# A change to a kernel

A Trainium2 kernel in raw Bass. Each change is traced through the code before it is run; then its result is given, and at the end why.

## The inputs

The reference program's inputs, by name, type and shape:

~~~text
x: float32 [2, 256, 512]
ctx_4096: float32 [2, 512, 512]
L0_attn_norm_w: float32 [512]
L0_attn_in_proj_w: float32 [18560, 512]
L0_attn_conv_w: float32 [10240, 4]
L0_attn_conv_b: float32 [10240]
L0_attn_dt_bias: float32 [128]
L0_attn_A_log: float32 [128]
L0_attn_Dp: float32 [128]
L0_attn_gnorm_w: float32 [8192]
L0_attn_out_proj_w: float32 [512, 8192]
L0_xattn_Wq: float32 [512, 512]
L0_xattn_Wk: float32 [512, 128]
L0_xattn_Wv: float32 [512, 128]
L0_xattn_Wo: float32 [512, 512]
L0_ffn_gate_w: float32 [513, 3]
L0_ffn_gate_b: float32 [3]
L0_ffn_w1: float32 [3, 512, 512]
L0_ffn_b1: float32 [3, 512]
L0_ffn_w2: float32 [3, 512, 512]
L0_ffn_b2: float32 [3, 512]
~~~

## The kernel

This version passes the check below. Parts that the changes do not touch are left out, as marked.

~~~python
from contextlib import ExitStack
import concourse.bass as bass
from concourse import mybir
ALU = mybir.AluOpType
ACT = mybir.ActivationFunctionType
AX = mybir.AxisListType
F32 = mybir.dt.float32
BF16 = mybir.dt.bfloat16
F32R = mybir.dt.float32r
P = 128
NB, SEQ, D = 2, 256, 512
T = NB * SEQ
TT = T // P
KD = D // P
HEADS, HD, GROUPS, NST = 128, 64, 8, 128
DIN = HEADS * HD
TILES = DIN // P
U = TILES // GROUPS
HG = HEADS // GROUPS
KC = 4
GCH = DIN // GROUPS
EPS = 1e-5
EB = SEQ
CS = 512
CT = NB * CS
AH, KVH, AD = 32, 8, 16
REP = AH // KVH
KVW = KVH * AD
SCALE = AD ** -0.5
NE = 3
VIS = int(SEQ * 0.3)
SEL_B = 35
# ... lines 33 to 39 stand in the diff
        early = EarlyInputs(nc, ctx)
        ssm_block(nc, A, x_acc, early)
        attention_ffn_block(nc, A, x_acc, early)
class EarlyInputs:
    def __init__(self, nc, ctx):
        self.space = ctx.enter_context(nc.sbuf_tensor("early_space", [P, HG * T], F32))
        self.loaded = ctx.enter_context(nc.semaphore("early_loaded"))
        at = 0
        def place(width):
            nonlocal at
            part = self.space[:, at:at + KD * width].rearrange("p (k o) -> p k o", k=KD)
# ... lines 51 to 53 left out
def ssm_block(nc, A, x_acc, early):
    acs_pos = nc.dram_tensor("acs_pos", [3, HEADS, T], BF16).ap()
    acs_neg = nc.dram_tensor("acs_neg", [3, HEADS, T], BF16).ap()
    exp_acs = nc.dram_tensor("exp_acs", [HEADS, NB, P], F32).ap()
    with ExitStack() as ctx:
        def sb(name, shape, dt=F32):
            return ctx.enter_context(nc.sbuf_tensor(name, shape, dt))
        def sem(name):
            return ctx.enter_context(nc.semaphore(name))
# ... lines 63 to 65 left out
        tr_ps = bank("tr_ps")
        dif_ps = [bank("dif_ps0"), bank("dif_ps1")]
        y_ps = bank("y_ps")
        st_ps = bank("st_ps")
        off_ps = bank("off_ps")
        dif_ring = [dif_ps[0], dif_ps[1], y_ps, off_ps]
        out_ps = [dif_ps[0], dif_ps[1], tr_ps, st_ps]
        ident = sb("ident", [P, P])
        causal = sb("causal", [P, P])
        ones = sb("ones", [P, P])
        norm_w = sb("norm_w", [P, KD])
        conv_w = sb("conv_w", [P, TILES + 2 * GROUPS, KC])
        conv_b = sb("conv_b", [P, TILES + 2 * GROUPS])
        d_skip = sb("d_skip", [P, TILES])
        gnorm = sb("gnorm", [P, TILES])
        dt_bias = sb("dt_bias", [P, 1])
        a_log = sb("a_log", [P, 1])
# ... lines 83 to 89 stand in the diff
        w_hi = sb("w_hi", [P, WR, KD, P], F32R)
        w_lo = sb("w_lo", [P, WR, KD, P], F32R)
        wo_raw = sb("wo_raw", [P, 2, 2, D])
        wo_hi = sb("wo_hi", [P, U, D], F32R)
        wo_lo = sb("wo_lo", [P, U, D], F32R)
        dif_l = sb("dif_l", [P, HG // 4, T], BF16)
        dif_r = sb("dif_r", [P, HG // 4, T], BF16)
# ... lines 97 to 111 stand in the diff
        y_lo = sb("y_lo", [P, U, T], F32R)
        sq_sum = sb("sq_sum", [P, T])
        mean_sq = sb("mean_sq", [P, TT])
        rstd_g = sb("rstd_g", [P, TT])
        minus_half = sb("minus_half", [P, 8])
        ss = sb("ss", [P, TT])
        rs = sb("rs", [P, TT])
        lead = sb("lead", [P, 8])
        lead_act = sb("lead_act", [P, 2])
        bn6 = sb("bn6", [P, TT, 6])
        mv = sb("mv", [P, TT, 2])
        a_neg = sb("a_neg", [P, 1])
        a_exp = sb("a_exp", [P, 1])
        sq = bT
        x_norm = m_mat[:, 0:4, :]
        dt_u = m_mat[:, 4, :]
        dt_abs = m_mat[:, 5, :]
        dt_e = m_mat[:, 6, :]
        dt_den = m_mat[:, 7, :]
        dt_z = m_mat[:, 8, :]
        dt_z2 = m_mat[:, 9, :]
        dt_s = m_mat[:, 10, :]
        dtT = m_mat[:, 11, :]
        acs = m_mat[:, 12, :]
        rest = m_mat[:, 13, :]
        decT = m_mat[:, 14, 0:NB * P]
        eT = m_mat[:, 14, NB * P:2 * NB * P]
        aT = m_mat[:, 15, :]
        rest2 = y_tmp[:, 1, :]
        sq_junk = y_tmp[:, 0, :]
        w_dt = gate[:, 0, :].rearrange("p (k o) -> p k o", k=KD)
        hT = [conv_acc[:, 0, :], conv_acc[:, 1, :], hid[:, 0, :], hid[:, 1, :]]
        x_tok = wo_raw[:].rearrange("p a b d -> p (a b) d")
        all_parts = m_mat[:, 0:3, :].rearrange("p k t -> p (k t)").bitcast(BF16).rearrange(
            "p (k t) -> p k t", k=6)
        parts, nparts = all_parts[:, 0:3, :], all_parts[:, 3:6, :]
        h_split = sem("h_split"); h_low = sem("h_low"); s_const = sem("s_const"); s_chan = sem("s_chan"); s_x = sem("s_x"); s_wdt = sem("s_wdt")
        w_loaded = [sem(f"w_loaded{i}") for i in range(WR)]
        w_hi_done = sem("w_hi_done"); w_lo_done = sem("w_lo_done")
        dif_loaded = sem("dif_loaded")
        e_loaded = [sem(f"e_loaded{i}") for i in range(2)]; wo_loaded = [sem(f"wo_loaded{i}") for i in range(2)]
# ... lines 153 to 164 stand in the diff
        rstd_ready = sem("rstd_ready"); out_ready = sem("out_ready"); out_added = sem("out_added")
        block = ctx.enter_context(nc.Block())
        HV = 2 * PAIRS
        def hid_half(u):
            return 2 + 2 * u
        def gate_half(u):
            return 3 + 2 * u
        @block.sync
        def _(sp):
            sp.dma_start(x_tok[:], A["x"]).then_inc(s_x, 16)
            for dst, src in ((ident, "ident"), (causal, "causal"), (norm_w, "norm_w"), (dt_bias, "dt_bias"),
                             (a_log, "a_log")):
                sp.dma_start(dst[:], A[src]).then_inc(s_const, 16)
# ... lines 178 to 181 left out
            def load_dif(g):
                for r in range(4):
                    for dst, src, row in ((dif_l, acs_neg, 3), (dif_r, acs_pos, 0)):
                        sp.dma_start(dst[32 * r + row:32 * r + row + 3],
                                     src[:, bass.ds(g * HG + r, HG // 4, 4), :]).then_inc(dif_loaded, 16)
            def load_e(g, q):
                for half in range(2):
                    src = exp_acs[bass.ds(g * HG + 4 * q + half, 2, 2)]
                    sp.dma_start(e_bc[half * HD:(half + 1) * HD, q % 2],
                                 src.unsqueeze(0).to_broadcast([HD, 2, NB, P])).then_inc(e_loaded[q % 2], 16)
            def load_wo(g, q):
                sp.dma_start(wo_raw[:, q % 2], A["w_out"][bass.ds(g * (U // 2) + q, 1)].rearrange(
# ... lines 194 to 200 stand in the diff
            load_wo(0, 0)
            load_wo(0, 1)
            sp.wait_ge(vec_step, V["parts"])
            sp.dma_start(acs_pos.rearrange("k h t -> h k t"), parts[:]).then_inc(scratch_out, 16)
            sp.dma_start(acs_neg.rearrange("k h t -> h k t"), nparts[:]).then_inc(scratch_out, 16)
            sp.wait_ge(act_step, S["eT"])
            sp.dma_start(exp_acs.rearrange("h b t -> h (b t)"), eT).then_inc(scratch_out, 16)
            sp.wait_ge(scratch_out, 48)
            sp.wait_ge(pool_step, 3)
            load_dif(0)
            load_e(0, 0)
# ... lines 212 to 221 left out
            def group(g, last):
                refill_w(g, 3)
                if not last:
                    sp.wait_ge(dif_ready, HG * g + HG)
# ... lines 226 to 246 left out
            sp.wait_ge(yd_ready, U * GROUPS)
            for name, dst in (("wk", early.wk), ("ctxT", early.ctxT), ("wv", early.wv), ("wq", early.wq)):
                sp.dma_start(dst, A[name]).then_inc(early.loaded, 16)
            sp.wait_ge(vec_step, V["ln"])
        @block.gpsimd
        def _(pool):
            nc.gpsimd.memset(dif_l[:], 1.0).then_inc(pool_step, 1)
            nc.gpsimd.memset(dif_r[:], 1.0).then_inc(pool_step, 1)
            nc.gpsimd.memset(minus_half[:], -0.5).then_inc(pool_step, 1)
            pool.wait_ge(pool_step, 3)
            pool.wait_ge(vec_step, V["ms"])
# ... lines 258 to 264 stand in the diff
                            dec_tok[:, :, bass.ds(g * HG + 2 * u + hh, 1)].to_broadcast([P, NB, HD]), ALU.mult)
                    ins.then_inc(hcd_done, 1)
                def gated_y(u):
                    pool.wait_ge(comb_done, U * g + u + 1 + 1)
                    late = y_tmp[:, u % 2, :].rearrange("p (b c t) -> p b c t", b=NB, c=2)[:, :, 1, :]
                    nc.gpsimd.tensor_tensor(late, late, off_tmp[:, u % 2], ALU.add).then_inc(y_added, 1)
                    pool.wait_ge(gate_done, U * g + u + 1 + 1)
                    pool.wait_ge(y_added, U * g + u + 1)
                    nc.gpsimd.tensor_tensor(y_tmp[:, u % 2, :], y_tmp[:, u % 2, :], gate[:, u % 2, :],
                                            ALU.mult).then_inc(gated, 1)
                def low_y(u):
# ... lines 276 to 282 left out
                    else:
                        nc.gpsimd.tensor_tensor(sq_sum[:].rearrange("p (c t) -> p c t", c=TT),
                                                sq[:].rearrange("p (c t) -> p c t", c=TT),
                                                ones[:].unsqueeze(1).to_broadcast([P, TT, P]), ALU.mult
# ... lines 287 to 302 left out
        def _(act):
# ... lines 304 to 308 left out
            act.wait_ge(s_const, 5 * 16)
            nc.scalar.activation(a_exp[:], a_log[:], ACT.Exp).then_inc(act_step, 1)
            act.wait_ge(pe_step, E["dt"])
            act.wait_ge(vec_step, V["u"])
            nc.scalar.activation(dt_abs, dt_u, ACT.Abs).then_inc(act_step, 1)
            act.wait_ge(act_step, 6)
            nc.scalar.activation(dt_e, dt_abs, ACT.Exp, scale=-1.0).then_inc(act_step, 1)
            act.wait_ge(vec_step, V["acs"])
            for b in range(NB):
                last = acs[:, b * EB + P - 1:b * EB + P]
                nc.scalar.activation(decT[:, b * P:(b + 1) * P], acs[:, b * EB:b * EB + P], ACT.Exp, bias=last,
# ... lines 320 to 326 stand in the diff
                act.wait_ge(vec_step, V["hT%d" % k])
                nc.scalar.copy(h_hi[:, k, :], hT[k]).then_inc(h_split, 1)
            def split_hi(g, n, ahead=0):
                j = n // 2
                act.wait_ge(w_loaded[j % WR], 16 * (PAIRS // WR * (g + ahead) + j // WR + 1))
                act.wait_ge(proj_ready, HV * (g + ahead) + n + 1)
                nc.scalar.copy(w_hi[:, n % WR].rearrange("p k o -> p (k o)"),
                               w_raw[:, j % WR, n % 2].rearrange("p k o -> p (k o)")).then_inc(w_hi_done, 1)
            act.wait_ge(vec_step, V["start"])
            for n in range(WR):
                split_hi(0, n)
            with act.Fori(0, GROUPS) as g:
                def tap(n, col, ps):
                    act.wait_ge(proj_ready, HV * g + (hid_half(n - 2) if n >= 2 else n) + 1 + WR)
                    act.wait_ge(hid_ready, (U + 2) * g + max(n - 1, 0) + 1)
# ... lines 342 to 350 stand in the diff
                def hid_tile(u):
                    act.wait_ge(comb_done, U * g + max(u - 1, 0) + 1)
                    silu(2 + u, hid[:, u % 2, :])
                def silu_gate(u):
                    act.wait_ge(proj_ready, HV * g + gate_half(u) + 1 + WR)
                    if u >= 2:
                        act.wait_ge(gated, U * g + u - 1)
# ... lines 358 to 367 stand in the diff
                    nc.scalar.activation(wo_hi[:, u, :], wo_raw[:, u // 2 % 2, u % 2, :], ACT.Copy,
                                         scale=gnorm[:, bass.ds(g * U + u, 1)]).then_inc(wo_hi_done, 1)
                def high_y(u):
                    act.wait_ge(gated, U * g + u + 1)
# ... lines 372 to 383 stand in the diff
                silu(1, cT[:])
                tap(2, bass.ds(g * U, 1), proj_ps[0])
                split_hi(g, gate_half(1))
                hid_tile(0)
# ... lines 388 to 395 stand in the diff
                        split_hi(g, 0, 1)
                    tap(2 + u, bass.ds(g * U + u, 1), proj_ps[0])
                    if u < U - 1:
                        split_hi(g, gate_half(u + 1))
                    else:
                        split_hi(g, 1, 1)
                    hid_tile(u)
                    if u >= 2:
# ... lines 404 to 413 stand in the diff
            n = [0]
            def step(ins, name=None, wait=True):
                n[0] += 1
                ins.then_inc(vec_step, 1)
                if name:
                    assert V[name] == n[0], (name, n[0])
                if wait:
                    dve.wait_ge(vec_step, n[0])
            step(nc.vector.memset(ones[:], 1.0))
            dve.wait_ge(act_step, 4)
# ... lines 424 to 449 left out
            for c in range(TT):
                step(nc.vector.tensor_tensor_scan(acs[:, c * P:(c + 1) * P], ones[:], aT[:, c * P:(c + 1) * P],
# ... lines 452 to 457 left out
            step(nc.vector.tensor_scalar(nparts[:], parts[:], -1.0, None, ALU.mult), "parts")
            dve.wait_ge(pe_step, E["dt_tr"])
            step(nc.vector.tensor_copy(dt_tok[:], tr_ps[:].rearrange("p (c h) -> p c h", c=TT)))
            dve.wait_ge(pe_step, E["dec_tr"])
            step(nc.vector.tensor_copy(dec_tok[:], st_ps[:, 0:NB * P].rearrange("p (b h) -> p b h", b=NB)), "start")
            nc.vector.memset(rstd_g[:], 0.0).then_inc(out_added, TT)
            for k, s in enumerate((conv_done, comb_done, ms_done, y_lo_done)):
                nc.vector.memset(lead[:, k:k + 1], 0.0).then_inc(s, 1)
            nc.vector.memset(lead[:, 6:7], 0.0).then_inc(proj_ready, WR)
            nc.vector.memset(lead[:, 7:8], 0.0).then_inc(sq_done, 1)
            for k in range(KD):
                dve.wait_ge(h_split, k + 1)
                nc.vector.tensor_tensor(h_lo[:, k, :], hT[k], h_hi[:, k, :].bitcast(F32), ALU.subtract
                                        ).then_inc(h_low, 1)
            def split_lo(g, n, ahead=0):
                dve.wait_ge(w_hi_done, HV * (g + ahead) + n + 1)
                nc.vector.tensor_tensor(w_lo[:, n % WR].rearrange("p k o -> p (k o)"),
                                        w_raw[:, n // 2 % WR, n % 2].rearrange("p k o -> p (k o)"),
                                        w_hi[:, n % WR].rearrange("p k o -> p (k o)").bitcast(F32), ALU.subtract
# ... lines 477 to 483 stand in the diff
                    acc = conv_acc[:, n % 2, :].rearrange("p (b t) -> p b t", b=NB)
                    src = ps[:].rearrange("p (b t) -> p b t", b=NB)
                    for k in range(1, KC):
                        ins = nc.vector.scalar_tensor_tensor(
                            acc[:, :, k:], src[:, :, :SEQ - k], conv_w[:, col, KC - 1 - k], acc[:, :, k:],
                            ALU.mult, ALU.add)
                        if k < KC - 1:
                            ins.then_inc(conv_step, 1)
                            if between:
                                between[k - 1]()
                            dve.wait_ge(conv_step, (KC - 2) * ((U + 2) * g + n) + k)
# ... lines 495 to 501 stand in the diff
                        dt_tok[:, :, bass.ds(g * HG + 2 * u, 2)].unsqueeze(3).to_broadcast([P, TT, 2, HD]),
                        ALU.mult).then_inc(hc_done, 1)
                def mix_head(h):
                    dve.wait_ge(exp_done, HG * g + h + 1)
                    nc.vector.tensor_tensor(m_mat[:, h, :], m_mat[:, h, :], cb[:], ALU.mult).then_inc(m_done, 1)
                def within(u):
                    dve.wait_ge(yd_ready, U * g + u + 1)
                    dve.wait_ge(y_lo_done, U * g + max(u - 1, 0) + 1)
                    dve.wait_ge(sq_done, U * g + max(u - 1, 0) + 1)
                    nc.vector.scalar_tensor_tensor(y_tmp[:, u % 2, :], hid[:, u % 2, :],
                                                   d_skip[:, bass.ds(g * U + u, 1)], y_ps[:], ALU.mult, ALU.add
                                                   ).then_inc(within_done, 1)
                def carried(u):
                    dve.wait_ge(e_loaded[u // 2 % 2], 32 * (2 * g + u // 4 + 1))
                    dve.wait_ge(off_ready, U * g + u + 1)
                    dve.wait_ge(within_done, U * g + u + 1)
                    nc.vector.tensor_tensor(off_tmp[:, u % 2], off_ps[:, 0:NB * P].rearrange("p (b t) -> p b t", b=NB),
                                            e_bc[:, u // 2 % 2, u % 2], ALU.mult).then_inc(comb_done, 1)
                def low_wo(u):
                    dve.wait_ge(wo_hi_done, U * g + u + 1)
                    nc.vector.scalar_tensor_tensor(wo_lo[:, u, :], wo_raw[:, u // 2 % 2, u % 2, :],
                                                   gnorm[:, bass.ds(g * U + u, 1)], wo_hi[:, u, :].bitcast(F32),
                                                   ALU.mult, ALU.subtract).then_inc(wo_lo_done, 1)
                conv(0, bass.ds(TILES + g, 1), proj_ps[0])
                split_lo(g, gate_half(0))
# ... lines 527 to 541 stand in the diff
                low_wo(0)
                for u in range(1, U):
                    to_tokens(u - 1)
                    if u < U - 1:
                        split_lo(g, hid_half(u + 1))
                    else:
                        split_lo(g, 0, 1)
                    conv(2 + u, bass.ds(g * U + u, 1), proj_ps[0],
                         (lambda: carried(u - 2) if u >= 2 else None, lambda: mix_head(2 * u)))
                    mix_head(2 * u + 1)
                    if u < U - 1:
                        split_lo(g, gate_half(u + 1))
# ... lines 554 to 558 left out
                carried(U - 2)
                split_lo(g, 2, 1)
                within(U - 1)
                carried(U - 1)
                dve.wait_ge(ss_ready, g + 1)
                nc.vector.tensor_scalar(mean_sq[:], off_ps[:, 0:TT], 1.0 / GCH, EPS, ALU.mult, ALU.add
                                        ).then_inc(ms_done, 1)
                dve.wait_ge(rstd_ready, g + 1)
                for t in range(TT):
                    dve.wait_ge(out_ready, TT * g + t + 1)
                    dve.wait_ge(out_added, TT * g + t + 1)
                    nc.vector.scalar_tensor_tensor(x_acc[:, t, :], out_ps[t][:], rstd_g[:, t:t + 1], x_acc[:, t, :],
                                                   ALU.mult, ALU.add).then_inc(out_added, 1)
            dve.wait_ge(out_added, TT * (GROUPS + 1))
# ... lines 573 to 582 left out
        def _(pe):
            pe.wait_ge(vec_step, V["xn"])
            pe.wait_ge(s_const, 5 * 16)
            for k in range(KD):
                if k >= 2:
                    pe.wait_ge(vec_step, V["hT%d" % (k - 2)])
                for t in range(TT):
                    ins = nc.tensor.transpose(proj_ps[k % 2][:, t * P:(t + 1) * P],
                                              x_norm[:, t, k * P:(k + 1) * P], ident[:])
# ... lines 592 to 594 left out
            for k in range(KD):
                ins = nc.tensor.matmul(proj_ps[0][:], w_dt[:, k, :], hT[k], start=k == 0, stop=k == KD - 1)
            ins.then_inc(pe_step, 1)
            pe.wait_ge(vec_step, V["dtT"])
            for c in range(TT):
                ins = nc.tensor.transpose(tr_ps[:, c * P:(c + 1) * P], dtT[:, c * P:(c + 1) * P], ident[:])
            ins.then_inc(pe_step, 1)
            pe.wait_ge(act_step, 9)
            for b in range(NB):
                ins = nc.tensor.transpose(st_ps[:, b * P:(b + 1) * P], decT[:, b * P:(b + 1) * P], ident[:])
# ... lines 605 to 611 stand in the diff
                    if 0 in ks:
                        pe.wait_ge(w_lo_done, HV * g + n + 1)
                        if n == 0:
                            pe.wait_ge(conv_done, (U + 2) * g + 1)
                        elif n == 1:
                            pe.wait_ge(gate_done, U * g + 1)
                        elif n == 3:
                            pe.wait_ge(conv_done, (U + 2) * g + 2 + 1)
                        elif n % 2:
                            pe.wait_ge(gate_done, U * g + (n - 3) // 2 + 1)
                        else:
                            u = (n - 2) // 2
                            pe.wait_ge(conv_done, (U + 2) * g + (u + 2 if u else 1) + 1)
                    for k in ks:
                        for i, (w, h) in enumerate(((w_hi, h_hi), (w_hi, h_lo), (w_lo, h_hi))):
                            ins = nc.tensor.matmul(ps[:], w[:, n % WR, k, :], h[:, k, :], start=k == 0 and i == 0,
# ... lines 628 to 668 stand in the diff
                        for hh in range(2):
                            rows = slice(hh * HD, (hh + 1) * HD)
                            ins = nc.tensor.matmul(y_ps[rows, cols], hc[:, u % 2, c, rows],
# ... lines 672 to 685 stand in the diff
                    for k in ks:
                        for i, (y, w) in enumerate(((y_hi, wo_hi), (y_hi, wo_lo), (y_lo, wo_hi))):
                            ins = nc.tensor.matmul(out_ps[t][:], y[:, k, t * P:(t + 1) * P], w[:, k, :],
                                                   start=k == 0 and i == 0, stop=k == U - 1 and i == 2)
                    if U - 1 in ks:
                        ins.then_inc(out_ready, 1)
                pe.wait_ge(dif_loaded, 128 * g + 128)
# ... lines 693 to 743 stand in the diff
                pe.wait_ge(comb_done, U * g + U + 1)
                for t in range(TT):
                    ins = nc.tensor.matmul(off_ps[:, t:t + 1], sq_sum[:, t * P:(t + 1) * P], ones[:, 0:1],
                                           start=True, stop=True)
                ins.then_inc(ss_ready, 1)
                pe.wait_ge(y_lo_done, U * g + U + 1)
                for t in range(TT):
                    out_proj(t, (7,))
def attention_ffn_block(nc, A, x_acc, early):
    k_parts_d = nc.dram_tensor("k_parts_d", [3, KVW, CT], BF16).ap()
# ... lines 754 to 756 left out
    with ExitStack() as ctx:
        def sb(name, shape, dt=F32):
            return ctx.enter_context(nc.sbuf_tensor(name, shape, dt))
        def sem(name):
            return ctx.enter_context(nc.semaphore(name))
# ... lines 762 to 767 left out
        ident = sb("ident2", [P, P])
# ... lines 769 to 781 left out
        ident_b = sb("ident_b2", [P, P], BF16)
# ... lines 783 to 844 left out
        def _(sp):
            sp.dma_start(ident[:], A["ident"]).then_inc(const_in, 16)
            sp.dma_start(ident_b[:], A["ident_b"]).then_inc(const_in, 16)
# ... lines 848 to 873 left out
            for name, dst in (("vision", vision), ("text", text), ("first", first), ("every", every),
                              ("b1", b1), ("gate_w", gate_w)):
                sp.dma_start(dst[:], A[name]).then_inc(small_in, 16)
# ... lines 877 to 923 left out
        def _(act):
            act.wait_ge(halves_set, 1)
            for b in range(NB):
                act.wait_ge(k_ready, b + 1)
                nc.scalar.copy(k_parts[:, 0, b * CS:(b + 1) * CS], banks[b]).then_inc(part1_done, 1)
            for b in range(NB):
                act.wait_ge(rest_done, b + 1)
                nc.scalar.copy(k_parts[:, 1, b * CS:(b + 1) * CS], rest[:, b, :]).then_inc(part2_done, 1)
            for j in range(KD + 1):
# ... lines 933 to 935 left out
                if j > 0:
                    act.wait_ge(rest_done, NB + j)
                    nc.scalar.copy(q_parts[:, 1, j - 1, :], rest[:, j - 1, :]).then_inc(part2_done, 1)
            def max_row(kv, s, h):
                act.wait_ge(mT_ready, REP * kv + h + 1)
                nc.scalar.copy(q_st[s][ROWS:ROWS + 3, h, :], odd_ps[ROWS:ROWS + 3, :]).then_inc(m_row_done, 1)
            def exps(kv, n):
                act.wait_ge(sc_ready, 8 * kv + n + 1)
                nc.scalar.activation(probs[:, n % 2, :], sc_ps[n % 2][:].rearrange("p a k -> p (a k)"), ACT.Exp
                                     ).then_inc(probs_done, 1)
            nc.scalar.copy(lead[:, 4:5], minus_half[:, 0:1]).then_inc(probs_done, 2)
            nc.scalar.copy(lead[:, 5:6], minus_half[:, 0:1]).then_inc(pv_done, 1)
            for h in (0, 1):
                max_row(0, 0, h)
            def head(kv, s, more=True):
                for n in range(2, 8):
                    exps(kv, n)
                    if n in (4, 5) and more:
                        max_row(kv + 1, (s + 1) % RING, n - 4)
                if more:
                    exps(kv + 1, 0)
                act.wait_ge(pv_ready, kv + 1)
                nc.scalar.copy(pv[:], pv_ps[:]).then_inc(pv_done, 1)
                if more:
                    exps(kv + 1, 1)
            exps(0, 0)
            exps(0, 1)
# ... lines 963 to 968 left out
            nc.scalar.activation(pe_[:], lg[:], ACT.Exp).then_inc(soft_out, 1)
# ... lines 970 to 976 left out
        def _(dve):
# ... lines 978 to 986 left out
            for b in range(NB):
                cols = slice(b * CS, (b + 1) * CS)
                dve.wait_ge(part2_done, b + 1)
                nc.vector.tensor_tensor(k_parts[:, 2, cols], rest[:, b, :], k_parts[:, 1, cols], ALU.subtract
# ... lines 991 to 1134 left out
        def _(pe):
# ... lines 1136 to 1148 left out
            def turn(src, ready, first_bank):
                for k in range(KD):
                    for t in range(TT):
                        ins = nc.tensor.transpose(banks[first_bank + k][:, t * P:(t + 1) * P],
                                                  src[:, t, k * P:(k + 1) * P], ident[:])
# ... lines 1154 to 1175 left out
            def max_row(kv, s, h, first=False):
# ... lines 1177 to 1182 left out
                for t in range(TT):
                    ins = nc.tensor.matmul(odd_ps[ROWS:ROWS + 3, t * P:(t + 1) * P], m_parts[:, s, t, h, :],
                                           ident_b[:], start=True, stop=True)
# ... lines 1186 to 1210 left out
            def turn_pv(kv):
# ... lines 1212 to 1214 left out
                for t in range(TT):
                    ins = nc.tensor.transpose(odd_ps[:, t * P:(t + 1) * P], pv[:, t * P:(t + 1) * P], ident[:])
# ... lines 1217 to 1317 left out
def kernel(**inputs):
    import numpy as np
    import concourse.bacc as bacc
    from concourse.bass_utils import run_bass_kernel_spmd
    w = {k: np.asarray(v) for k, v in inputs.items()}
    def columns(vec, n):
        return np.ascontiguousarray(vec.reshape(n, P).T)
# ... lines 1325 to 1328 left out
    parts = {}
# ... lines 1330 to 1332 left out
    main = np.stack([hid_w, gate_w], axis=2).reshape(GROUPS, U, P, 2, KD, P)
    bc = np.stack([b_w, c_w], axis=2)[:, None]
    pairs = np.concatenate([bc, main], axis=1).reshape(GROUPS * PAIRS, P, 2, KD, P)
    parts["w_main"] = np.concatenate([pairs, np.zeros((PAIRS,) + pairs.shape[1:], np.float32)])
    parts["w_dt"] = weight_tiles(wi[2 * DIN + 2 * GROUPS * NST:])[0]
    parts["w_out"] = w["L0_attn_out_proj_w"].T.reshape(GROUPS * U // 2, 2, P, D).transpose(0, 2, 1, 3)
    parts["x"] = w["x"].reshape(TT, P, D).transpose(1, 0, 2)
    nch = TILES + 2 * GROUPS
    parts["conv_w"] = w["L0_attn_conv_w"].reshape(nch, P, KC).transpose(1, 0, 2)
    parts["conv_b"] = columns(w["L0_attn_conv_b"], nch)
    parts["norm_w"] = columns(w["L0_attn_norm_w"], KD)
    parts["gnorm"] = columns(w["L0_attn_gnorm_w"], TILES)
    parts["d_skip"] = columns(np.repeat(w["L0_attn_Dp"], HD), TILES)
    parts["dt_bias"] = w["L0_attn_dt_bias"].reshape(HEADS, 1)
    parts["a_log"] = w["L0_attn_A_log"].reshape(HEADS, 1)
# ... lines 1348 to 1355 stand in the diff
    parts["ctxT"] = rows_k(w["ctx_4096"].reshape(CT, D).T)
    parts["wk"], parts["wv"] = rows_k(w["L0_xattn_Wk"]), rows_k(w["L0_xattn_Wv"])
    parts["wq"], parts["wo"] = rows_k(w["L0_xattn_Wq"]), rows_k(w["L0_xattn_Wo"])
    parts["w1"] = w["L0_ffn_w1"].reshape(NE, KD, P, D).transpose(2, 0, 1, 3)
    parts["w2"] = w["L0_ffn_w2"].reshape(NE, KD, P, D).transpose(2, 0, 1, 3)
    parts["b1"] = w["L0_ffn_b1"].reshape(NE, KD, P).transpose(2, 0, 1)
    parts["b2"] = w["L0_ffn_b2"]
    parts["gate_w"] = rows_k(w["L0_ffn_gate_w"][:D])
    parts["gate_r"] = w["L0_ffn_gate_w"][D]
    parts["gate_b"] = w["L0_ffn_gate_b"]
    token = np.arange(P).reshape(P, 1) * np.ones((1, P))
    parts["vision"] = (token < VIS).astype(np.float32)
    parts["text"] = (token >= VIS).astype(np.float32)
    parts["every"] = np.ones((P, P), np.float32)
    parts["first"] = (token == 0).astype(np.float32)
    nc = bacc.Bacc("TRN2", target_bir_lowering=False, num_devices=1)
    arrays, aps = {}, {}
    for name, a in parts.items():
        arrays["in_" + name] = np.ascontiguousarray(a)
# ... lines 1375 to 1378 left out
    got = np.asarray(r.results[0]["out_dram"]).reshape(P, TT, D)
    return np.ascontiguousarray(got.transpose(1, 0, 2).reshape(NB, SEQ, D))
~~~

## The check

Each version is built for the chip and then run in the instruction-level simulator with its race detector on. The run must end, and the outputs must be finite and agree with the reference within bounds. A version can fail by a data race, a semaphore race, a deadlock, NaN or inf, wrong values, a read of memory that it has not written, or a refusal by the build. The simulator fills memory that was never written with NaN and refuses most reads of bytes that still belong to an earlier tile.

## Change 1, to the kernel above

~~~diff
--- before.py
+++ after.py
@@ -33,7 +33,6 @@
 RING = 3
 PAIRS = U + 1
 WR = 3
-BIG = 1e38
 def decoder_program(nc, A):
     with ExitStack() as ctx:
         x_acc = ctx.enter_context(nc.sbuf_tensor("x_acc", [P, TT, D], F32))
@@ -83,7 +82,6 @@
         h_hi = sb("h_hi", [P, KD, T], F32R)
         h_lo = sb("h_lo", [P, KD, T], F32R)
         ident_b = sb("ident_b", [P, P], BF16)
-        above = sb("above", [P, TT, P], BF16)
         dt_tok = sb("dt_tok", [P, TT, HEADS])
         dec_tok = sb("dec_tok", [P, NB, HEADS])
         w_raw = sb("w_raw", [P, WR, 2, KD, P])
@@ -97,15 +95,14 @@
         e_bc = sb("e_bc", [P, 2, 2, NB, P])
         bT = sb("bT", [P, T])
         cT = sb("cT", [P, T])
-        b_tok = sb("b_tok", [P, NB, P])
         cb = sb("cb", [P, T])
+        cb_off = sb("cb_off", [P, NB, P])
         m_mat = early.space[:].rearrange("p (h t) -> p h t", h=HG)
         conv_acc = sb("conv_acc", [P, 2, T])
         hid = sb("hid", [P, 2, T])
         gate = sb("gate", [P, 2, T])
         hc = sb("hc", [P, 2, TT, P])
         hcd = sb("hcd", [P, 2, NB, P])
-        state = sb("state", [P, 2, NB, P])
         y_tmp = sb("y_tmp", [P, 2, T])
         off_tmp = sb("off_tmp", [P, 2, NB, P])
         y_hi = sb("y_hi", [P, U, T], F32R)
@@ -153,12 +150,11 @@
         scratch_out = sem("scratch_out");
         act_step = sem("act_step"); vec_step = sem("vec_step"); pool_step = sem("pool_step")
         pe_step = sem("pe_step")
-        proj_ready = sem("proj_ready"); dif_ready = sem("dif_ready"); exp_done = sem("exp_done")
+        proj_ready = sem("proj_ready"); dif_ready = sem("dif_ready"); exp_done = sem("exp_done"); below_done = sem("below_done")
         tap_done = sem("tap_done"); conv_step = sem("conv_step"); conv_done = sem("conv_done")
         hid_ready = sem("hid_ready"); gate_done = sem("gate_done")
         tr_ready = sem("tr_ready"); hc_done = sem("hc_done"); hcd_done = sem("hcd_done")
         cb_ready = sem("cb_ready"); cb_done = sem("cb_done"); m_done = sem("m_done")
-        st_ready = sem("st_ready"); st_copied = sem("st_copied")
         yd_ready = sem("yd_ready"); off_ready = sem("off_ready"); comb_done = sem("comb_done"); within_done = sem("within_done")
         y_added = sem("y_added"); y_hi_done = sem("y_hi_done"); y_lo_done = sem("y_lo_done"); gated = sem("gated"); sq_done = sem("sq_done")
         squared = sem("squared"); wo_hi_done = sem("wo_hi_done"); wo_lo_done = sem("wo_lo_done"); ss_ready = sem("ss_ready"); ms_done = sem("ms_done")
@@ -194,7 +190,7 @@
                     "a p u o -> (a p) u o")).then_inc(wo_loaded[q % 2], 16)
             for j in range(WR):
                 load_w(0, j)
-            for dst, src in ((ident_b, "ident_b"), (above, "above"), (conv_w, "conv_w"), (conv_b, "conv_b"), (d_skip, "d_skip"),
+            for dst, src in ((ident_b, "ident_b"), (conv_w, "conv_w"), (conv_b, "conv_b"), (d_skip, "d_skip"),
                              (gnorm, "gnorm")):
                 sp.dma_start(dst[:], A[src]).then_inc(s_chan, 16)
             sp.wait_ge(vec_step, V["x2"])
@@ -258,7 +254,7 @@
             nc.gpsimd.tensor_tensor(rs[:], ss[:], minus_half[:, 0:TT], ALU.pow).then_inc(pool_step, 1)
             with pool.Fori(0, GROUPS) as g:
                 def decay(u):
-                    pool.wait_ge(hc_done, (U + 1) * g + 2 + u)
+                    pool.wait_ge(hc_done, U * g + u + 1)
                     for hh in range(2):
                         ins = nc.gpsimd.tensor_tensor(
                             hcd[:, u % 2, :, hh * HD:(hh + 1) * HD], hc[:, u % 2, 0:TT:2, hh * HD:(hh + 1) * HD],
@@ -320,7 +316,7 @@
                                      scale=-1.0).then_inc(act_step, 1)
             nc.scalar.activation(eT.rearrange("p (b t) -> p b t", b=NB),
                                  acs.rearrange("p (b t) -> p b t", b=NB)[:, :, P:2 * P], ACT.Exp).then_inc(act_step, 1)
-            act.wait_ge(s_chan, 6 * 16)
+            act.wait_ge(s_chan, 5 * 16)
             for k, s in enumerate((hid_ready, gate_done)):
                 nc.scalar.copy(lead_act[:, k:k + 1], ones[:, 0:1]).then_inc(s, 1)
             for k in range(KD):
@@ -342,9 +338,17 @@
                     nc.scalar.activation(conv_acc[:, n % 2, :], ps[:], ACT.Identity, bias=conv_b[:, col],
                                          scale=conv_w[:, col, KC - 1]).then_inc(tap_done, 1)
                 def exps(h0, h1):
+                    def below(h):
+                        act.wait_ge(dif_ready, HG * g + h + 1)
+                        nc.scalar.activation(dif_ring[h % 4][:], dif_ring[h % 4][:], ACT.Relu, scale=-1.0
+                                             ).then_inc(below_done, 1)
+                    below(h0)
                     for h in range(h0, h1):
-                        act.wait_ge(dif_ready, HG * g + h + 1)
-                        nc.scalar.activation(m_mat[:, h, :], dif_ring[h % 4][:], ACT.Exp).then_inc(exp_done, 1)
+                        if h + 1 < h1:
+                            below(h + 1)
+                        act.wait_ge(below_done, HG * g + h + 1)
+                        nc.scalar.activation(m_mat[:, h, :], dif_ring[h % 4][:], ACT.Exp, scale=-1.0
+                                             ).then_inc(exp_done, 1)
                 def silu(n, dst):
                     act.wait_ge(conv_done, (U + 2) * g + n + 1 + 1)
                     nc.scalar.activation(dst, conv_acc[:, n % 2, :], ACT.Silu).then_inc(hid_ready, 1)
@@ -358,10 +362,6 @@
                     else:
                         act.wait_ge(y_lo_done, U * g + 1)
                     nc.scalar.activation(gate[:, u % 2, :], proj_ps[1][:], ACT.Silu).then_inc(gate_done, 1)
-                def state_copy(u):
-                    act.wait_ge(st_ready, U * g + u + 1)
-                    nc.scalar.copy(state[:, u % 2], st_ps[:, 0:NB * P].rearrange("p (b t) -> p b t", b=NB)
-                                   ).then_inc(st_copied, 1)
                 def scale_wo(u):
                     if u % 2 == 0:
                         act.wait_ge(wo_loaded[u // 2 % 2], 16 * (2 * g + u // 4 + 1))
@@ -372,12 +372,13 @@
                     nc.scalar.copy(y_hi[:, u, :], y_tmp[:, u % 2, :]).then_inc(y_hi_done, 1)
                     act.wait_ge(sq_done, U * g + u + 1)
                     nc.scalar.activation(sq[:], y_tmp[:, u % 2, :], ACT.Square).then_inc(squared, 1)
-                exps(0, 6)
+                exps(0, 4)
                 tap(0, bass.ds(TILES + g, 1), proj_ps[0])
                 split_hi(g, gate_half(0))
-                exps(6, 12)
+                exps(4, 8)
                 tap(1, bass.ds(TILES + GROUPS + g, 1), proj_ps[1])
                 split_hi(g, hid_half(1))
+                exps(8, 12)
                 exps(12, 16)
                 act.wait_ge(sq_done, U * g + 1)
                 silu(0, bT[:])
@@ -388,8 +389,6 @@
                 silu_gate(0)
                 scale_wo(0)
                 for u in range(1, U):
-                    if u >= 2:
-                        state_copy(u - 2)
                     if u < U - 1:
                         split_hi(g, hid_half(u + 1))
                     else:
@@ -404,10 +403,8 @@
                         high_y(u - 2)
                     silu_gate(u)
                     scale_wo(u)
-                state_copy(U - 2)
                 split_hi(g, 2, 1)
                 high_y(U - 2)
-                state_copy(U - 1)
                 high_y(U - 1)
         @block.vector
         def _(dve):
@@ -477,7 +474,7 @@
                                         ).then_inc(w_lo_done, 1)
             for first in range(WR):
                 split_lo(0, first)
-            dve.wait_ge(s_chan, 6 * 16)
+            dve.wait_ge(s_chan, 5 * 16)
             with dve.Fori(0, GROUPS) as g:
                 def conv(n, col, ps, between=()):
                     dve.wait_ge(tap_done, (U + 2) * g + n + 1)
@@ -495,7 +492,7 @@
                         else:
                             ins.then_inc(conv_done, 1)
                 def to_tokens(u):
-                    dve.wait_ge(tr_ready, (U + 1) * g + 2 + u)
+                    dve.wait_ge(tr_ready, U * g + u + 1)
                     nc.vector.tensor_tensor(
                         hc[:, u % 2].rearrange("p c (h d) -> p c h d", h=2),
                         tr_ps[:].rearrange("p (c h d) -> p c h d", c=TT, h=2),
@@ -527,15 +524,14 @@
                 conv(1, bass.ds(TILES + GROUPS + g, 1), proj_ps[1])
                 split_lo(g, hid_half(1))
                 conv(2, bass.ds(g * U, 1), proj_ps[0])
-                dve.wait_ge(tr_ready, (U + 1) * g + 1)
-                nc.vector.tensor_copy(b_tok[:], tr_ps[:, 0:NB * P].rearrange("p (b t) -> p b t", b=NB)
-                                      ).then_inc(hc_done, 1)
                 dve.wait_ge(cb_ready, g + 1)
                 nc.vector.tensor_tensor(cb[:].rearrange("p (c t) -> p c t", c=TT),
                                         y_ps[:].rearrange("p (c t) -> p c t", c=TT),
                                         causal[:].unsqueeze(1).to_broadcast([P, TT, P]), ALU.mult
                                         ).then_inc(cb_done, 1)
-                dve.wait_ge(cb_done, g + 1)
+                nc.vector.tensor_copy(cb_off[:], st_ps[:, 0:NB * P].rearrange("p (b t) -> p b t", b=NB)
+                                      ).then_inc(cb_done, 1)
+                dve.wait_ge(cb_done, 2 * g + 1)
                 split_lo(g, gate_half(1))
                 mix_head(0)
                 mix_head(1)
@@ -605,7 +601,7 @@
             ins.then_inc(pe_step, 1)
             pe.wait_ge(vec_step, V["start"])
             pe.wait_ge(h_low, KD)
-            pe.wait_ge(s_chan, 6 * 16)
+            pe.wait_ge(s_chan, 5 * 16)
             with pe.Fori(0, GROUPS) as g:
                 def project(n, ks=range(KD)):
                     ps = proj_ps[n % 2]
@@ -628,41 +624,32 @@
                                                    stop=k == KD - 1 and i == 2)
                     if KD - 1 in ks:
                         ins.then_inc(proj_ready, 1)
-                def difs(h0, h1):
-                    for h in range(h0, h1):
-                        if h >= 4:
-                            pe.wait_ge(exp_done, HG * g + h - 3)
-                        r, j = 32 * (h % 4), h // 4
-                        nc.tensor.matmul(dif_ring[h % 4][:], ident_b[:], above[:].rearrange("p c t -> p (c t)"),
-                                         start=True, stop=False)
-                        for c in range(TT):
-                            cols = slice(c * P, (c + 1) * P)
-                            ins = nc.tensor.matmul(dif_ring[h % 4][:, cols], dif_l[r:r + 6, j, cols],
-                                                   dif_r[r:r + 6, j, cols], start=False, stop=c == TT - 1)
-                        ins.then_inc(dif_ready, 1)
+                def difs(q):
+                    if q:
+                        pe.wait_ge(exp_done, HG * g + 4 * q)
+                    for c in range(TT):
+                        cols = slice(c * P, (c + 1) * P)
+                        for i in range(4):
+                            r = 32 * i
+                            ins = nc.tensor.matmul(dif_ring[i][:, cols], dif_l[r:r + 6, q, cols],
+                                                   dif_r[r:r + 6, q, cols], start=True, stop=True)
+                            if c == TT - 1:
+                                ins.then_inc(dif_ready, 1)
                 def transposes(u):
+                    if u == 0:
+                        pe.wait_ge(out_added, TT * g + 3)
                     pe.wait_ge(hid_ready, (U + 2) * g + 3 + u + 1)
-                    pe.wait_ge(hc_done, (U + 1) * g + 1 + u)
+                    pe.wait_ge(hc_done, U * g + u)
                     for c in range(TT):
                         cols = slice(c * P, (c + 1) * P)
                         ins = nc.tensor.transpose(tr_ps[:, cols], hid[:, u % 2, cols], ident[:])
                     ins.then_inc(tr_ready, 1)
-                def states(u):
-                    pe.wait_ge(hcd_done, U * g + u + 1)
-                    if u == 0:
-                        pe.wait_ge(out_added, TT * g + TT)
-                    else:
-                        pe.wait_ge(st_copied, U * g + u)
-                    for b in range(NB):
-                        ins = nc.tensor.matmul(st_ps[:, b * P:(b + 1) * P], b_tok[:, b, :], hcd[:, u % 2, b, :],
-                                               start=True, stop=True)
-                    ins.then_inc(st_ready, 1)
                 def within(u):
                     if u == 0:
-                        pe.wait_ge(cb_done, g + 1)
+                        pe.wait_ge(cb_done, 2 * g + 1)
                     else:
                         pe.wait_ge(within_done, U * g + u)
-                    pe.wait_ge(hc_done, (U + 1) * g + 2 + u)
+                    pe.wait_ge(hc_done, U * g + u + 1)
                     pe.wait_ge(m_done, HG * g + 2 * u + 2)
                     for c in range(TT):
                         cols = slice(c * P, (c + 1) * P)
@@ -672,14 +659,14 @@
                                                    m_mat[:, 2 * u + hh, cols], start=True, stop=True)
                     ins.then_inc(yd_ready, 1)
                 def carried(u):
-                    pe.wait_ge(st_copied, U * g + u + 1)
+                    pe.wait_ge(hcd_done, U * g + u + 1)
                     if u == 0:
+                        pe.wait_ge(cb_done, 2 * g + 2)
                         pe.wait_ge(ms_done, g + 1)
                     else:
                         pe.wait_ge(comb_done, U * g + u + 1)
                     for b in range(NB):
-                        late = slice(b * EB + P, (b + 1) * EB)
-                        ins = nc.tensor.matmul(off_ps[:, b * P:(b + 1) * P], state[:, u % 2, b, :], cT[:, late],
+                        ins = nc.tensor.matmul(off_ps[:, b * P:(b + 1) * P], hcd[:, u % 2, b, :], cb_off[:, b, :],
                                                start=True, stop=True)
                     ins.then_inc(off_ready, 1)
                 def out_proj(t, ks):
@@ -693,51 +680,46 @@
                 pe.wait_ge(comb_done, U * g + 1)
                 pe.wait_ge(ms_done, g + 1)
                 pe.wait_ge(out_added, TT * g + 2)
-                for n in range(2):
-                    difs(6 * n, 6 * n + 3)
-                    project(n, (0, 1))
-                    difs(6 * n + 3, 6 * n + 6)
-                    project(n, (2, 3))
-                difs(12, 16)
+                difs(0)
+                project(0)
+                difs(1)
+                project(1)
+                difs(2)
                 project(hid_half(0))
-                project(gate_half(0), (0, 1))
-                pe.wait_ge(hid_ready, (U + 2) * g + 1 + 1)
-                pe.wait_ge(out_added, TT * g + 3)
-                for b in range(NB):
-                    ins = nc.tensor.transpose(tr_ps[:, b * P:(b + 1) * P], bT[:, b * EB:b * EB + P], ident[:])
-                ins.then_inc(tr_ready, 1)
-                project(gate_half(0), (2, 3))
+                difs(3)
+                project(gate_half(0))
                 pe.wait_ge(hid_ready, (U + 2) * g + 2 + 1)
                 pe.wait_ge(exp_done, HG * g + HG)
+                pe.wait_ge(out_added, TT * g + TT)
                 for c in range(TT):
                     cols = slice(c * P, (c + 1) * P)
-                    ins = nc.tensor.matmul(y_ps[:, cols], bT[:, cols], cT[:, cols], start=True, stop=True)
+                    nc.tensor.matmul(y_ps[:, cols], bT[:, cols], cT[:, cols], start=True, stop=True)
+                for b in range(NB):
+                    early_s, late_t = slice(b * EB, b * EB + P), slice(b * EB + P, (b + 1) * EB)
+                    ins = nc.tensor.matmul(st_ps[:, b * P:(b + 1) * P], bT[:, early_s], cT[:, late_t],
+                                           start=True, stop=True)
                 ins.then_inc(cb_ready, 1)
                 for u in range(1, U):
                     project(hid_half(u), (0, 1))
                     transposes(u - 1)
                     project(hid_half(u), (2, 3))
-                    if u >= 2:
-                        carried(u - 2)
                     project(gate_half(u))
                     within(u - 1)
-                    states(u - 1)
+                    carried(u - 1)
                 pe.wait_ge(y_lo_done, U * g + 4 + 1)
                 out_proj(0, range(0, 4))
                 transposes(U - 1)
                 out_proj(1, range(0, 4))
-                carried(U - 2)
                 within(U - 1)
-                states(U - 1)
+                carried(U - 1)
                 pe.wait_ge(wo_lo_done, U * g + U)
                 pe.wait_ge(y_lo_done, U * g + U - 2 + 1)
                 out_proj(0, (4, 5))
                 out_proj(1, (4, 5))
-                carried(U - 1)
                 pe.wait_ge(y_lo_done, U * g + U - 1 + 1)
                 out_proj(0, (6,))
                 out_proj(1, (6,))
-                pe.wait_ge(hc_done, (U + 1) * g + U + 1)
+                pe.wait_ge(hc_done, U * g + U)
                 out_proj(2, range(7))
                 out_proj(3, range(7))
                 pe.wait_ge(sq_done, U * g + U + 1)
@@ -1348,8 +1330,6 @@
     parts["ident"] = np.eye(P, dtype=np.float32)
     import ml_dtypes
     parts["ident_b"] = np.eye(P).astype(ml_dtypes.bfloat16)
-    parts["above"] = np.ascontiguousarray(np.broadcast_to(
-        (np.tril(np.ones((P, P)), -1) * -BIG)[:, None], (P, TT, P))).astype(ml_dtypes.bfloat16)
     parts["causal"] = np.triu(np.ones((P, P), np.float32))
     def rows_k(m):
         return m.reshape(-1, P, m.shape[-1]).transpose(1, 0, 2)
~~~

### Trace

1. The hunks in order.
- `BIG`, `above`, its DMA and its host array go.
- `b_tok` becomes `cb_off` [P, NB, P], and `state` goes.
- `below_done` is added; `st_ready` and `st_copied` go.
- Pool `decay` waits `hc_done` at `U*g+u+1`.
- The three printed `s_chan` waits become 80.
- ACT `exps` gains an in-place Relu on PSUM, its calls are regrouped in fours, and `state_copy` goes.
- DVE `to_tokens` waits `tr_ready` at `U*g+u+1`. The `b_tok` copy goes, and a copy `st_ps` to `cb_off` adds a second `cb_done` per group.
- PE `difs(q)` writes four banks, `states` goes, and `carried` uses `hcd` and `cb_off`. The `bT` transposes go, and `bT`/`cT` products into `st_ps` are added.

2. Constants. U=8, HG=16, TT=4, NB=2, HV=18. SP now issues `ident_b`, `conv_w`, `conv_b`, `d_skip` and `gnorm`: 5 x 16 = 80, equal to the waits. SBUF use falls: `cb_off` takes the size of `b_tok`, while `above` and `state` disappear.

3. Algebra of the mask. The old value was exp(dif - 1e38) above the causal line. The new one is relu(-dif), then Exp with `scale=-1.0`, that is exp(min(dif, 0)). A kept entry is a decay with dif at or below 0, up to rounding, so it is unchanged. A masked entry is at most 1 and is multiplied by `cb`, which `causal` has zeroed. Could an inf meet that zero? The Relu clamps every positive dif to 0, so exp never exceeds 1.

4. Algebra of the carried part. Old: state[n,p] = sum over s of b[s,n] hcd[s,p], then times cT[n,t]. New: `st_ps` = bT[:, early_s].T @ cT[:, late_t], giving [s,t]; then `hcd[:, u % 2, b, :]` as lhsT gives [p,t] = sum over s of hcd[s,p] cb_off[s,t]. It is the same sum reassociated, in fp32 both times. The slices are early b*256..+128 and late b*256+128..+128, as before.

5. In-place Relu. ScalarE may read and write fp32 PSUM. Relu is in every table set, per the Trainium skill's activation page. For h=0: below(0) waits `dif_ready` 16g+1, below(1) is issued, `act.wait_ge(below_done, HG*g+1)`, then Exp of bank 0. The last head, 3 of a call, issues no further below and waits for 4. Could below(h+1)'s increment satisfy the wait for h? All increments come from ACT, a strict FIFO queue, so value h+1 follows the h-th Relu. Per group there are 16 increments, so the base 16g matches.

6. `difs(q)`. Head 4q+i uses r=32i, j=q, bank `dif_ring[i]`; the old mapping was h%4 and h//4, the same. Two row tiles of one tiling mode may not write one bank and quadrant together: here tile i always writes bank i. Each slice uses `start=True`, which clears bits and not data, and nothing accumulates, so earlier column slices survive. `dif_ready` fires at c=3 for i=0..3, in head order; the tensor page states that matmuls complete in program order. SP's reload of `dif_l` waits 16g+16, the very last of these matmuls.

7. Bank reuse in `difs`. q=0: `out_added` 4g+2 frees `dif_ps0/1`. `comb_done` 8g+1 (lead of 1) and `ms_done` g+1 free `y_ps` and `off_ps`, since the last DVE `carried` follows `within_done`. q=1,2,3 wait `exp_done` 16g+4, +8, +12, after which no Relu or Exp touches the four banks. The `y_ps` product waits `exp_done` 16g+16.

8. Deadlock at a group's start.
- ACT runs exps(0,4), tap(0), exps(4,8), tap(1), exps(8,12), exps(12,16); PE runs difs(0), project(0), difs(1), project(1), difs(2), project(2), difs(3), project(3).
- difs(1) needs exp 4, issued before tap(0). tap(1) needs project(1), after difs(1), whose heads ACT takes first. difs(3) needs exp 12, which stands after split_hi of tile 4; that needs only project(1).
- project(3) needs conv(1) and w_lo of tile 3, and DVE gets both after tap(1).
- The `cb` products need silu(1), which needs conv(1). DVE waits `cb_ready` after conv(2), and tap(2) follows silu(1) on ACT. No cycle appears.

9. `st_ps` is also `out_ps[3]`. Before the new product PE waits `out_added` 4g+4; the lead is 4 and each group adds 4, so all four adds of group g-1 are done. For `tr_ps`, `out_ps[2]`, transposes(0) waits 4g+3. Later out_proj(3) overwrites `st_ps`: has the DVE copy read it? carried(0) waited `cb_done` at 2g+2 on PE, which closes it.

10. `cb_done` now counts two. The mask multiply gives 2g+1 and the copy 2g+2, in DVE order. mix_head and PE within(0) need only `cb` and a free `y_ps`, hence 2g+1. carried(0) asks for 2g+2. `cb_ready` hangs on the final `st_ps` matmul, after the `y_ps` ones. Rewriting `cb_off` in group g+1 waits `cb_ready` g+2, behind carried(7) of group g in PE order.

11. Count rebasing of `hc_done` and `tr_ready`. Each now has 8 per group. g=0,u=0: transposes waits 0, to_tokens waits tr 1, decay waits hc 1. g=1,u=3: 11, 12, 12. Last, g=7,u=7: 63, 64, 64. out_proj(2) waits `hc_done` 8g+8, so `tr_ps` has been read.

12. What the removed `states` waits protected.
- `hc` reuse: to_tokens(u) overwrites the slot decay(u-2) read. PE carried(u-1) waits `hcd_done` 8g+u before transposes(u), so decay(u-1) is finished.
- `hcd` reuse: decay(u) overwrites what carried(u-2) read; carried(u-2) precedes transposes(u) on PE, and decay(u) follows `tr_ready` through `hc_done`. For u=7, transposes(7) comes after the loop, which held carried(5) and carried(6).

13. `off_ps` timing. carried(u-1) ends trip u and waits `comb_done` 8g+u, DVE carried(u-2). DVE runs that between taps of conv(2+u), which needs project(hid_half(u)), issued earlier in the same PE trip, and `off_ready` from trip u-1. For u=1 it waits `ms_done`. In the tail, carried(7) needs DVE carried(6), fed by trip 7's PE carried(6). No circular wait results.

14. `bT` is also `sq`. The new products read it; the first Square in high_y(0) waits `gated`, which waits `comb_done`, which waits `off_ready`, behind those products on PE. `cT` is rewritten only in the next group, after silu(0)'s `sq_done` chain. `hid` reuse still rests on `comb_done` in `hid_tile`, whose DVE chain covers within(u-2) and its `yd_ready`.

15. Left-out lines of SP, Pool and DVE cannot be checked for further users of the changed counts; the printed lines show none stale.

16. Weighing. The riskiest new access is the Relu writing PSUM banks that PE refills four at a time; `pe.wait_ge(exp_done, HG * g + 4 * q)` closes it. Next comes `st_ps` shared with out_proj, closed by `pe.wait_ge(cb_done, 2 * g + 2)`. Values, counts and order all agree, so a pass is expected.

Verdict before the run: it passes the check (chance of passing: 88 in 100).

### Result

The version passed the check. It also gave the right result on a Trainium2 chip.

## Why change 1 passed

A near version produced NaN or inf:

~~~text
NonfiniteError: dt.float32@dif_ps0_set:[[512, 128], [1, 512]]_acted has 32512 nonfinite elements, 49.609375%
~~~

From that version to this one:

~~~diff
--- before.py
+++ after.py
@@ -151,5 +151,5 @@
         act_step = sem("act_step"); vec_step = sem("vec_step"); pool_step = sem("pool_step")
         pe_step = sem("pe_step")
-        proj_ready = sem("proj_ready"); dif_ready = sem("dif_ready"); exp_done = sem("exp_done")
+        proj_ready = sem("proj_ready"); dif_ready = sem("dif_ready"); exp_done = sem("exp_done"); below_done = sem("below_done")
         tap_done = sem("tap_done"); conv_step = sem("conv_step"); conv_done = sem("conv_done")
         hid_ready = sem("hid_ready"); gate_done = sem("gate_done")
@@ -339,7 +339,15 @@
                                          scale=conv_w[:, col, KC - 1]).then_inc(tap_done, 1)
                 def exps(h0, h1):
+                    def below(h):
+                        act.wait_ge(dif_ready, HG * g + h + 1)
+                        nc.scalar.activation(dif_ring[h % 4][:], dif_ring[h % 4][:], ACT.Relu, scale=-1.0
+                                             ).then_inc(below_done, 1)
+                    below(h0)
                     for h in range(h0, h1):
-                        act.wait_ge(dif_ready, HG * g + h + 1)
-                        nc.scalar.activation(m_mat[:, h, :], dif_ring[h % 4][:], ACT.Exp).then_inc(exp_done, 1)
+                        if h + 1 < h1:
+                            below(h + 1)
+                        act.wait_ge(below_done, HG * g + h + 1)
+                        nc.scalar.activation(m_mat[:, h, :], dif_ring[h % 4][:], ACT.Exp, scale=-1.0
+                                             ).then_inc(exp_done, 1)
                 def silu(n, dst):
                     act.wait_ge(conv_done, (U + 2) * g + n + 1 + 1)
@@ -371,5 +379,6 @@
                 tap(1, bass.ds(TILES + GROUPS + g, 1), proj_ps[1])
                 split_hi(g, hid_half(1))
-                exps(8, 16)
+                exps(8, 12)
+                exps(12, 16)
                 act.wait_ge(sq_done, U * g + 1)
                 silu(0, bT[:])
@@ -492,6 +501,5 @@
                 def mix_head(h):
                     dve.wait_ge(exp_done, HG * g + h + 1)
-                    nc.vector.scalar_tensor_tensor(m_mat[:, h, :], m_mat[:, h, :], 1.0, cb[:], ALU.min, ALU.mult
-                                                   ).then_inc(m_done, 1)
+                    nc.vector.tensor_tensor(m_mat[:, h, :], m_mat[:, h, :], cb[:], ALU.mult).then_inc(m_done, 1)
                 def within(u):
                     dve.wait_ge(yd_ready, U * g + u + 1)
~~~

The additive `-BIG` mask before the exponential went; the multiply by `cb` after it, which was already there, is now the only mask. The differences above the causal line are then positive, so their exponential can overflow. The line that keeps it finite is `ACT.Relu, scale=-1.0`, followed by `ACT.Exp, scale=-1.0`. Together they give exp(min(dif, 0)), at most 1, and `cb`, already multiplied by `causal`, makes the masked product zero. In the kernel before the change, `above` did that work.

The near version ran `ACT.Exp` straight on the bank and clamped only afterwards, with `ALU.min` in `mix_head`. Its message reports 32512 nonfinite elements in the activated view of `dif_ps0`. That equals 4 x 127 x 128 / 2, the count of strictly masked entries in four 128 x 128 blocks out of 65536, so very likely exactly those overflowed. The message does not name the head. The deciding rule is the check's own: NaN or inf in an activation's result fails, even if a later `min` would remove it. The near version on the chip: not run.

The look-ahead also needs the call split. Within one call `below(h + 1)` precedes the Exp of h. A single `exps(8, 16)` would wait for head 12 before Exp 11, while `difs(3)` waits `exp_done` at 16g+12. `exps(8, 12)` and `exps(12, 16)` avoid that cycle. Such a joined call with the Relu: not run.

The trace in hindsight. The forecast was right. Step 3 decided it: it asked whether an inf could meet the zero of `cb` and closed that with the Relu clamp. Step 5 closed the look-ahead at each call's end. Step 8 is false in one detail: "DVE gets both after tap(1)". `split_lo(g, gate_half(0))` stands between `conv(0)` and `conv(1)`, and its `split_hi` precedes tap(1) on ACT, so only conv(1) needs tap(1); the absence of a cycle is unaffected. Step 15 left open users of the changed counts in omitted lines; the pass settles them for the simulator, and the correct chip result agrees.

To carry over. When a causal mask before an exponential is dropped in favour of one after it, check that the masked arguments are clamped before the exponential. If the clamp looks one head ahead, check that no call crosses a point where the producer waits for the current head.
